# A change to a kernel

A Trainium2 kernel in raw Bass. Each change is traced through the code before it is run; then its result is given, and at the end why.

## The reference

~~~python
import numpy as np
import jax
import jax.numpy as jnp
def _softmax(x, axis=-1):
    return jax.nn.softmax(x, axis=axis)
def _gelu(x):
    return jax.nn.gelu(x, approximate=True)
def _silu(x):
    return jax.nn.silu(x)
def _sigmoid(x):
    return jax.nn.sigmoid(x)
def _layernorm(x, axis=-1, eps=1e-05):
    m = jnp.mean(x, axis=axis, keepdims=True)
    v = jnp.var(x, axis=axis, keepdims=True)
    return (x - m) / jnp.sqrt(v + eps)
def _scatter_add(tgt, idx, src, axis=0):
    return tgt.at[idx].add(src)
def _segment_sum(src, seg, n):
    return jax.ops.segment_sum(src, seg, n)
kernel_name = 'mk_adaln_d1_jaxref_r8_2eb056'
def setup_inputs(seed: int=0):
    np.random.seed(seed)
    _w = jnp.asarray
    def _L0_attn_setup():
        import math
        import jax, jax.numpy as jnp
        import numpy as np
        D_MODEL = 128
        N_HEADS = 16
        D_K = D_MODEL // N_HEADS
        D_C = 32
        B, S = (2, 256)
        key = jax.random.key(seed)
        ks = jax.random.split(key, 7)
        sd = lambda fan_in: 1.0 / math.sqrt(fan_in)
        return {'x': jax.random.normal(ks[0], (B, S, D_MODEL), dtype=jnp.float32), 'W_dq': jax.random.uniform(ks[1], (D_MODEL, D_C), minval=-sd(D_MODEL), maxval=sd(D_MODEL), dtype=jnp.float32), 'W_uq': jax.random.uniform(ks[2], (D_C, N_HEADS * D_K), minval=-sd(D_C), maxval=sd(D_C), dtype=jnp.float32), 'W_dkv': jax.random.uniform(ks[3], (D_MODEL, D_C), minval=-sd(D_MODEL), maxval=sd(D_MODEL), dtype=jnp.float32), 'W_uk': jax.random.uniform(ks[4], (D_C, N_HEADS * D_K), minval=-sd(D_C), maxval=sd(D_C), dtype=jnp.float32), 'W_uv': jax.random.uniform(ks[5], (D_C, N_HEADS * D_K), minval=-sd(D_C), maxval=sd(D_C), dtype=jnp.float32), 'W_o': jax.random.uniform(ks[6], (N_HEADS * D_K, D_MODEL), minval=-sd(N_HEADS * D_K), maxval=sd(N_HEADS * D_K), dtype=jnp.float32)}
    _L0_attn_in = _L0_attn_setup()
    def _L0_ffn_setup():
        import jax, jax.numpy as jnp
        import numpy as np
        B, T, C = (2, 64, 128)
        I = 512
        E = 8
        K = 2
        key = jax.random.key(seed)
        ks = jax.random.split(key, 8)
        s = 0.02
        return {'x': jax.random.normal(ks[0], (B, T, C), jnp.float32), 'Wr1': jax.random.normal(ks[1], (C, C // 4), jnp.float32) * s, 'br1': jnp.zeros((C // 4,), jnp.float32), 'Wr2': jax.random.normal(ks[2], (C // 4, E), jnp.float32) * s, 'br2': jnp.zeros((E,), jnp.float32), 'Ws1': jax.random.normal(ks[3], (C, I), jnp.float32) * s, 'bs1': jnp.zeros((I,), jnp.float32), 'Ws2': jax.random.normal(ks[4], (I, C), jnp.float32) * s, 'bs2': jnp.zeros((C,), jnp.float32), 'We1': jax.random.normal(ks[5], (E, C, I), jnp.float32) * s, 'be1': jnp.zeros((E, I), jnp.float32), 'We2': jax.random.normal(ks[6], (E, I, C), jnp.float32) * s, 'be2': jnp.zeros((E, C), jnp.float32)}
    _L0_ffn_in = _L0_ffn_setup()
    _L0_c = _w((lambda *s: np.random.randn(*s).astype(np.float32) * 0.05)(2, 128))
    _L0_wmod = _w((lambda *s: np.random.randn(*s).astype(np.float32) * 0.05)(128, 6 * 128) * 128 ** (-0.5))
    _d = {'L0_attn_x': _L0_attn_in['x'], 'L0_attn_W_dq': _L0_attn_in['W_dq'], 'L0_attn_W_uq': _L0_attn_in['W_uq'], 'L0_attn_W_dkv': _L0_attn_in['W_dkv'], 'L0_attn_W_uk': _L0_attn_in['W_uk'], 'L0_attn_W_uv': _L0_attn_in['W_uv'], 'L0_attn_W_o': _L0_attn_in['W_o'], 'L0_ffn_Wr1': _L0_ffn_in['Wr1'], 'L0_ffn_br1': _L0_ffn_in['br1'], 'L0_ffn_Wr2': _L0_ffn_in['Wr2'], 'L0_ffn_br2': _L0_ffn_in['br2'], 'L0_ffn_Ws1': _L0_ffn_in['Ws1'], 'L0_ffn_bs1': _L0_ffn_in['bs1'], 'L0_ffn_Ws2': _L0_ffn_in['Ws2'], 'L0_ffn_bs2': _L0_ffn_in['bs2'], 'L0_ffn_We1': _L0_ffn_in['We1'], 'L0_ffn_be1': _L0_ffn_in['be1'], 'L0_ffn_We2': _L0_ffn_in['We2'], 'L0_ffn_be2': _L0_ffn_in['be2'], 'L0_c': _L0_c, 'L0_wmod': _L0_wmod}
    _x0 = _d['L0_attn_x']
    _d['L0_attn_x'] = jax.random.normal(jax.random.fold_in(jax.random.key(seed), 1), (2, 1024, 128), dtype=_x0.dtype)
    del _x0
    return _d
def reference(L0_attn_x, L0_attn_W_dq, L0_attn_W_uq, L0_attn_W_dkv, L0_attn_W_uk, L0_attn_W_uv, L0_attn_W_o, L0_ffn_Wr1, L0_ffn_br1, L0_ffn_Wr2, L0_ffn_br2, L0_ffn_Ws1, L0_ffn_bs1, L0_ffn_Ws2, L0_ffn_bs2, L0_ffn_We1, L0_ffn_be1, L0_ffn_We2, L0_ffn_be2, L0_c, L0_wmod):
    def _L0_attn_ref(x, W_dq, W_uq, W_dkv, W_uk, W_uv, W_o):
        import math
        import jax, jax.numpy as jnp
        import numpy as np
        D_MODEL = 128
        N_HEADS = 16
        D_K = D_MODEL // N_HEADS
        D_C = 32
        B, S = (2, 256)
        Bx, Sx, _ = x.shape
        c_q = x @ W_dq
        Q = (c_q @ W_uq).reshape(Bx, Sx, N_HEADS, D_K)
        c_kv = x @ W_dkv
        K = (c_kv @ W_uk).reshape(Bx, Sx, N_HEADS, D_K)
        V = (c_kv @ W_uv).reshape(Bx, Sx, N_HEADS, D_K)
        scores = jnp.einsum('bqhd,bkhd->bhqk', Q, K) / math.sqrt(D_K)
        causal = jnp.tril(jnp.ones((Sx, Sx), dtype=bool))
        scores = jnp.where(causal, scores, -jnp.inf)
        attn = jax.nn.softmax(scores, axis=-1)
        out = jnp.einsum('bhqk,bkhd->bqhd', attn, V).reshape(Bx, Sx, N_HEADS * D_K)
        return out @ W_o
    def _L0_ffn_ref(x, Wr1, br1, Wr2, br2, Ws1, bs1, Ws2, bs2, We1, be1, We2, be2):
        import jax, jax.numpy as jnp
        import numpy as np
        B, T, C = (2, 64, 128)
        I = 512
        E = 8
        K = 2
        Bb, Tt, Cc = x.shape
        xf = x.reshape(-1, Cc)
        logits = jax.nn.relu(xf @ Wr1 + br1) @ Wr2 + br2
        gates = jax.nn.softmax(logits, axis=-1)
        tg, ti = jax.lax.top_k(gates, K)
        tg = jax.nn.softmax(tg / K, axis=-1)
        out = jax.nn.silu(xf @ Ws1 + bs1) @ Ws2 + bs2
        for e in range(E):
            h = jax.nn.silu(xf @ We1[e] + be1[e]) @ We2[e] + be2[e]
            w = jnp.sum(tg * (ti == e), axis=-1)
            out = out + w[:, None] * h
        return out.reshape(Bb, Tt, Cc)
    x = L0_attn_x
    mod = (_silu(L0_c) @ L0_wmod).reshape(L0_c.shape[0], 6, 1, -1)
    sa, ca, ga, sb, cb, gb = (mod[:, 0], mod[:, 1], mod[:, 2], mod[:, 3], mod[:, 4], mod[:, 5])
    ga = (2 * (ga >= 0) - 1) * jnp.maximum(jnp.abs(ga), 0.25)
    gb = (2 * (gb >= 0) - 1) * jnp.maximum(jnp.abs(gb), 0.25)
    h = _layernorm(x, axis=-1) * (1 + ca) + sa
    x = x + ga * _L0_attn_ref(h, L0_attn_W_dq, L0_attn_W_uq, L0_attn_W_dkv, L0_attn_W_uk, L0_attn_W_uv, L0_attn_W_o)
    h = _layernorm(x, axis=-1) * (1 + cb) + sb
    x = x + gb * _L0_ffn_ref(h, L0_ffn_Wr1, L0_ffn_br1, L0_ffn_Wr2, L0_ffn_br2, L0_ffn_Ws1, L0_ffn_bs1, L0_ffn_Ws2, L0_ffn_bs2, L0_ffn_We1, L0_ffn_be1, L0_ffn_We2, L0_ffn_be2)
    return x
_drawn_inputs = setup_inputs
def setup_inputs(seed=0):
    import zlib
    import numpy as np
    out = dict(_drawn_inputs(seed))
    spreads = {'L0_ffn_br1': (0.0, 2.0),
     'L0_ffn_br2': (0.0, 2.0),
     'L0_ffn_bs1': (0.0, 2.0),
     'L0_ffn_bs2': (0.0, 2.0),
     'L0_ffn_be1': (0.0, 2.0),
     'L0_ffn_be2': (0.0, 2.0)}
    factors = {'L0_attn_W_dq': 8.0,
     'L0_attn_W_uq': 8.0,
     'L0_attn_W_dkv': 8.0,
     'L0_attn_W_uk': 8.0,
     'L0_attn_W_uv': 8.0,
     'L0_attn_W_o': 8.0,
     'L0_ffn_Wr1': 31.125,
     'L0_ffn_Wr2': 15.67,
     'L0_ffn_Ws1': 26.184,
     'L0_ffn_Ws2': 17.798,
     'L0_ffn_We1': 25.163,
     'L0_ffn_We2': 18.665}
    for name, (base, spread) in spreads.items():
        noise = np.random.default_rng([zlib.crc32(name.encode()), seed]).standard_normal(out[name].shape)
        drawn = base * np.exp(spread * noise) if base else spread * noise
        out[name] = jnp.asarray(drawn.astype(out[name].dtype))
    for name, factor in factors.items():
        out[name] = (out[name] * factor).astype(out[name].dtype)
    return out
~~~

## The kernel

This version passes the check below. Parts that the changes do not touch are left out, as marked.

~~~python
from contextlib import ExitStack
import concourse.bass as bass
from concourse import mybir
ALU = mybir.AluOpType
ACT = mybir.ActivationFunctionType
AX_X = mybir.AxisListType.X
F32 = mybir.dt.float32
BF16 = mybir.dt.bfloat16
U32 = mybir.dt.uint32
I32 = mybir.dt.int32
P = 128
LOWEST = -3.0e38
ONES2 = 1.0019378662109375
EPS = 1e-5
HQ = 4
# ... lines 16 to 18 left out
HALF = 512
QW = HQ * HALF
NBUF = 5
def max_units():
    out = []
    for c in range(2):
        for i in range(4 * c, 4 * c + 4):
            w = P * (i - 4 * c + 1)
            n = HALF // w if w < 384 else 1
            if c:
                out += [(c, i, h, 1, 0, HALF, False, 0) for h in range(HQ)]
            out += [(c, i, h, n, HALF * c, w, True, c) for h in range(0, HQ, n)]
    return out
def score_units():
    out = []
    for c in range(2):
        for j in range(4 * c + 4):
            q0 = max(HALF * c, P * j)
            w = HALF * (c + 1) - q0
            n = HALF // w if w < 384 else 1
            out += [(c, j, h, n, q0, w, P * j == q0) for h in range(0, HQ, n)]
    return out
MAXU = max_units()
SCORE = score_units()
NM = len(MAXU)
NU = len(SCORE)
GROUPS = [(c, j) for c in range(2) for j in range(4 * c + 4)]
NG = len(GROUPS)
LAST_MAX = [max(k for k, m in enumerate(MAXU) if m[0] == c) for c in range(2)]
FIRST_SCORE = [min(k for k, u in enumerate(SCORE) if u[0] == c) for c in range(2)]
LAST_SCORE = [max(k for k, u in enumerate(SCORE) if u[0:2] == g) for g in GROUPS]
FIRST_OF = [min(k for k, u in enumerate(SCORE) if u[0:2] == g) for g in GROUPS]
LAST_GROUP = [max(k for k, g in enumerate(GROUPS) if g[0] == c) for c in range(2)]
AHEAD = 20
MAXES_AFTER = [2] * 4 + [3] * 4 + [2] * 2 + [1] * 5 + [2 if g % 4 == 0 else 1 for g in range(28)]
FILL_AFTER = {8: 1, 9: 2, 10: 3}
FILLERS = {(0, k): 2 if k < 3 else 1 for k in (0, 1, 2, 3, 4, 5, 7, 8, 10)}
SPLIT = 5
LAG = 3
OUT = 3
LAST_LAG = 4
BETWEEN = {(0, 3): [("val", 0, 0)], (0, 7): [("val", 1, 0)], (0, 6): [("xturn", 2, 0)], (0, 9): [("xturn", 3, 0)], (0, 11): [("proj", 4, 0)], (0, 14): [("proj", 5, 0)],
           (0, 17): [("proj", 6, 0)], (0, 21): [("proj", 7, 0)], (0, 26): [("val", 2, 0)], (0, 31): [("val", 3, 0)],
           (2, 3): [("mod", 0, 0)], (2, 9): [("gates", 0, 0)]}
LATE = {(3, 10): ("rowmod", 0, 0),
        (4, 18): ("at", 0, 0), (4, 21): ("wo", 0, 0), (4, 24): ("at", 1, 0), (4, 27): ("wo", 1, 0),
        (5, 1): ("x2t", 0, 0), (5, 4): ("rt", 0, 0), (5, 7): ("lg", 0, 0), (5, 18): ("pf", 0, 0),
        (5, 24): ("x2t", 1, 0), (5, 27): ("rt", 1, 0), (5, 31): ("lg", 1, 0), (6, 3): ("pf", 1, 0),
        (7, 20): ("at", 2, 0), (7, 23): ("wo", 2, 0), (7, 33): ("x2t", 2, 0), (7, 36): ("rt", 2, 0)}
SPARE_BANK = {(kind, g, 0) for kind in ("at", "wo", "x2t", "rt", "lg", "pf") for g in range(2)}
UPS = [("up", c, f) for c in range(4) for f in range(4)]
DOWNS = [("down", c, i) for c in range(4) for i in range(4)]
ON_ACT = {("gates", 0, 0), ("proj", 4, 0), ("proj", 5, 0), ("proj", 6, 0), ("proj", 7, 0), *(("val", g, 0) for g in range(4)), ("at", 0, 0), ("at", 1, 0), ("at", 3, 0), ("at", 3, 1), ("x2t", 0, 0), ("x2t", 1, 0), ("x2t", 3, 0), ("x2t", 3, 1), ("rt", 0, 0), ("rt", 1, 0), ("rt", 3, 0), ("rt", 3, 1), *UPS}
TILES = [9, 8, 22]
FIRST_TILE = [0, 9, 17]
ROUTED = 39
FIRST_DOWN = 14
STEP_OF = {("at", 0): 0, ("at", 1): 0, ("wo", 0): 1, ("wo", 1): 2, ("root", 0): 3, ("root", 1): 4, ("x2t", 0): 5,
           ("x2t", 1): 5, ("rt", 0): 6, ("rt", 1): 6, ("lg", 0): 7, ("lg", 1): 7, ("pick", 0): 8, ("pf", 0): 9}
THIRD_AT = {"lg": 0, "pf": 1}
LISTS = {2: (1, (0, 1)), 3: (1, (2,)), 4: (1, (3,)), 10: (2, (0,)), 11: (2, (1,)), 12: (2, (2,)), 13: (2, (3,))}
FIRST_LIST = (3, 5, 7, 9)
NOT_IN_RING = ("score", "weigh", "xturn", "begin", "first", "head", "tail", "root", "pick", "list", "odds")
SEND_LAG, SEND_EVERY = 3, 4
NORM_AT = 6
VALUES_AT = 13
def attention_order(tasks):
    order = []
    maxes = [(t, k) for t in range(tasks) for k in range(NM)]
    turns = []
    outs = []
    group = 0
    def turn_due():
        for x in turns:
            x[0] -= 1
        while turns and turns[0][0] <= 0:
            order.append(("turn", *turns.pop(0)[1]))
    def next_max():
        turn_due()
        if maxes:
            t, k = maxes.pop(0)
            order.append(("max", t, k))
            order.extend(BETWEEN.get((t, k), []))
            if k in LAST_MAX:
                turns.append([SPLIT, (t, LAST_MAX.index(k))])
    for _ in range(AHEAD):
        next_max()
    for g in range(tasks * NU):
        order.append(("score", g // NU, g % NU))
        if (g // NU, g % NU) in LATE:
            order.append(LATE[g // NU, g % NU])
        for _ in range(MAXES_AFTER[g] if g < len(MAXES_AFTER) else 1):
            next_max()
        while group < tasks * NG:
            single = group < NG or group >= NG * (tasks - 1)
            pair = 1 if single else 2
            lag = LAG if group < NG * (tasks - 1) else LAST_LAG
            if NU * (group // NG) + LAST_SCORE[group % NG + pair - 1] > g - lag:
                break
            for k in range(group % NG, group % NG + pair):
                order.append(("weigh", group // NG, k))
                if k in LAST_GROUP:
                    outs.append((g + OUT + (group // NG == tasks - 1) + 2 * (group // NG == tasks - 2 and k == NG - 1),
                                 (group // NG, LAST_GROUP.index(k))))
            group += pair
        while outs and outs[0][0] <= g:
            order.append(("out", *outs.pop(0)[1]))
    while group < tasks * NG:
        order.append(("weigh", group // NG, group % NG))
        if group % NG in LAST_GROUP:
            outs.append((0, (group // NG, LAST_GROUP.index(group % NG))))
        group += 1
    order += [("out", *x) for _, x in outs[:-1]]
    order += [("begin", 0, 0), ("half", 3, 0), ("half", 3, 1), ("first", 0, 0), UPS[0], UPS[1]]
    for i in range(ROUTED):
        order.append(("head", i, 0))
        order += [(kind, 3, h) for (kind, h), step in STEP_OF.items() if step == i]
        order += [(kind, 2, 0) for kind, step in THIRD_AT.items() if step == i]
        if i in LISTS:
            order += [("list", LISTS[i][0], part) for part in LISTS[i][1]]
        if i + 2 < len(UPS):
            order.append(UPS[i + 2])
        if 0 <= i - FIRST_DOWN < len(DOWNS):
            order.append(DOWNS[i - FIRST_DOWN])
        if i == ROUTED - 4:
            order.append(("odds", 0, 0))
        order.append(("tail", i, 0))
    return order
def unit_banks(units, turned_out):
    last_of, held, prior = {}, [], []
    last, chain, ring = False, 0, 0
    after = units.index(turned_out)
    lent = None
    for a, (kind, t, k) in enumerate(units):
        last = last or kind == "half"
        if last:
            b = (3, 0, 2)[chain % 3]
            chain += 1
        elif (kind, t, k) in SPARE_BANK:
            b = 4
        elif kind in ("proj", "val"):
            b = 5
        elif a > after:
            b = 1 + a % 2
            lent = lent or last_of[0]
        else:
            b = ring % 3
            ring += 1
        held.append(b)
        prior.append(last_of.get(b))
        last_of[b] = (kind, t, k)
        if not last:
            turned = last_of.get(1)
    return held, prior, turned, lent
def span(g, h):
    return (4 * g + 2 * h, 2) if g == 3 else (4 * g, 4)
def adaln_layer(nc, x, cT, wmod, wdqT, wdkvT, wuq, wuk, wuv, wo, wr1, br1, wr2, br2,
                ws1, ws2, bs2, we1, we2, be2, b1T, out):
    B, S, C = x.shape
    assert (B, S, C) == (2, 1024, 128)
    NT = B * S // P
    NE = we1.shape[0]
    FF = ws1.shape[1]
    NF = FF // P
    NQ = 16 // HQ
    T = B * NQ
    ORDER = attention_order(T)
    AUX = [x for x in ORDER if x[0] not in NOT_IN_RING
           and (x[0] != "down" or x[2] == 3)]
    HELD, PRIOR, LAST_TURN, LOAN = unit_banks(AUX, ("turn", T - 1, 1))
    WIDE = next(NU * t + k for kind, t, k in ORDER[ORDER.index(("turn", T - 1, 1)):] if kind == "score")
    PLACE = {x: a for a, x in enumerate(AUX)}
    BY_ACT = [x for x in AUX if x in ON_ACT]
    BY_DVE = [x for x in AUX if x not in ON_ACT]
    LENT, BACK, task = {}, {}, None
    for kind, t, k in ORDER:
        if kind == "out" and k == 0:
            task = t
        elif (kind, t, k) in SPARE_BANK:
            LENT[kind, t, k] = task
            BACK[task + 1] = (kind, t, k)
    FREED = {x: n + 1 for units in (BY_ACT, BY_DVE) for n, x in enumerate(units)}
    DIAGONAL = [(t, k) for t in range(T) for k in range(NM) if MAXU[k][6]]
    RING = 3
    NLOAD = 9
    TOK = B * S
    SLOTS = S * B
    REGION = SLOTS // P + 1
    SPARE = ROUTED - SLOTS * 2 // P
    ROWW = C + 1
    XR = 16
    ROWS = 16
    ROUND = 1.5 * 2 ** 23
    FREE = 8
    with ExitStack() as ctx:
        def sb(name, shape, dt):
            return ctx.enter_context(nc.sbuf_tensor(name, shape, dt))
        def sem(name):
            return ctx.enter_context(nc.semaphore(name))
        sc = ctx.enter_context(nc.psum_tensor("sc", [P, RING, 512], F32))
        mx = ctx.enter_context(nc.psum_tensor("mx", [P, RING, 512], F32))
        oacc = ctx.enter_context(nc.psum_tensor("oacc", [P, 2, 512], F32))
        aux = mx[:, 1:3, :]
        bank = [sc[:, 0, :], sc[:, 1, :], sc[:, 2, :], mx[:, 0, :]]
        unit = [(mx[:, 0, :], mx[:, 1, :], mx[:, 2, :], sc[:, 2, :], oacc[:, 0, :], oacc[:, 1, :])[b] for b in HELD]
        x_sb = sb("x_sb", [P, NT, C], F32)
        cT_sb = sb("cT_sb", [P, B], F32)
        cs = sb("cs", [P, B], F32)
        csB = sb("csB", [P, B, P], F32)
# ... lines 228 to 240 left out
        after = sb("after", [P, HQ, P], BF16)
        later = sb("later", [P, HALF], F32)
        masked = sb("masked", [P, 2, HALF], F32)
# ... lines 244 to 263 left out
        pr = sb("pr", [P, NBUF, HQ, HALF], F32)
# ... lines 265 to 274 left out
        raw = [attn[:, 4 * k:4 * k + 4, :].rearrange("p n c -> p (n c)") for k in (2, 3)] + [
            hT[:, HALF * k:HALF * k + HALF] for k in range(2)]
        gsgn, gabs = (raw[k].rearrange("p (k b c) -> p k b c", k=2, b=B) for k in range(2))
        ones3 = pr[0:3, NBUF - 1, 0, 0:HALF // 2].bitcast(BF16)
        aT = [hT[:, 1024:1536], hT[:, 1536:2048], hT[:, 1536:2048], osb[:, 0, :]]
        sT = [[pr[:, c, f, :] for f in range(NF)] for c in range(4)]
# ... lines 281 to 294 left out
        hid = pr[:, 4, 0:2, :]
        scales = pr[:, 0:2, :, :].rearrange("p a h (m c) -> p (a h m) c", c=P)[:, 0:24, :].rearrange(
# ... lines 297 to 327 left out
        pastw = sb("pastw", [P, max(TILES), NE], F32)
        tile_e = sb("tile_e", [P, max(TILES)], F32)
        tile_q = sb("tile_q", [P, max(TILES)], F32)
        tile_i = sb("tile_i", [P, ROUTED], I32)
        tile_r = sb("tile_r", [P, ROUTED], I32)
        rowz = sb("rowz", [P, NE], I32)
        idle = sb("idle", [P, 256], F32)
        bcur = sb("bcur", [P, FREE, NF], F32)
        turned = sb("turned", [P, 2], F32)
        sh_up = sb("sh_up", [P, FF], F32)
        sh_dn = sb("sh_dn", [P, NF, C], F32)
        NH = HQ * NQ
        kd = nc.dram_tensor("k_parts", [B, NQ, DK, 3, HQ, S], BF16, kind="Internal").ap()
        qd = nc.dram_tensor("q_parts", [B, 2, 3, NQ, DK, HQ, HALF], BF16, kind="Internal").ap()
        q0 = nc.dram_tensor("first_q_parts", [3, DK, HQ, HALF], BF16, kind="Internal").ap()
        xd = nc.dram_tensor("slot_rows", [(NE * REGION + SPARE) * P, ROWW], F32, kind="Internal").ap()
        yd = nc.dram_tensor("token_results", [2 * TOK + (NE + SPARE) * P, C], F32, kind="Internal").ap()
        names = """x_in0 x_in1 x_in2 x_in3 c_in wm_in0 wm_in1 wq_in wo_in w2_in k_out q_out parts_out0 parts_out1 ones_out first_q first_k s_in0 s_in1 s_in2 negrow y_out ew_in
            rows_in0 rows_in1 rows_in2 rows_in3 rows_in4 rows_in5 rows_in6 rows_in7 rows_in8 rows_in9 rows_in10 rows_in11 rows_in12 rows_in13 rows_in14 rows_in15
            y_stored0 y_stored1 y_stored2 y_stored3 y_stored4 y_stored5 y_stored6 y_stored7 y_stored8 y_stored9 y_stored10 y_stored11 y_stored12 y_stored13 y_stored14 y_stored15 y0_ready
            blank_ready filled rowz_ready x3_ready sent0 sent1 sent2 sent3 odd_sent2 odd_sent3 rowi_ready list_ready tile_ready
            shift_ready yk_in0 yk_in1 yk_in2 yk_in3 bg_ready chosen_ready rowmod_ready h2_ready
            xt_ready xt_done up_w down_w hid_ready y_done
            const_ready pad_ready chain_v chain_p chain_a cs_ready csb_ready comp_ready wqkv_ready mod_ready mod_done r1b_ready ones_ready
            var_ready std_ready xn_ready xT_ready hT_ready qk_ready hi_ready r1_ready mid_ready lo_ready lo1_ready
            sel_ready rows_ready rows_out aux_ready aux_free negm_ready neg3_ready score_ready exp_done
            vb_ready pv_done o_done var2_ready
            xn2_ready gx_ready up_ready dn_ready acc_done y_ready wog_ready
            act_free rowm_ready gs_ready scale0_ready scale1_ready sum_ready""".split()
        s = {n: sem(n) for n in names}
        x_in = [s[f"x_in{k}"] for k in range(4)]
        parts_out = [s["parts_out0"], s["parts_out1"]]
        s_in = [s[f"s_in{k}"] for k in range(3)]
        rows_in = [s[f"rows_in{k}"] for k in range(XR)]
        sent = [s[f"sent{k}"] for k in range(4)]
        sent_by = {g: (sent[g], s[f"odd_sent{g}"]) for g in (2, 3)}
        y_stored = [s[f"y_stored{k}"] for k in range(ROWS)]
        yk_in = [s[f"yk_in{k}"] for k in range(4)]
        block = ctx.enter_context(nc.Block())
        QK = [(0, 0, 0), (0, 1, 0), (0, 1, 1), (0, 0, 1)] + [(1, kq, half) for half in range(2) for kq in range(2)]
        qk_bank = [bank[2], oacc[:, 0, :], mx[:, 2, :], bank[2]]
        picks = pr[:, 0, :, :].rearrange("p h n -> p (h n)").bitcast(BF16)[:, 0:2 * 3 * HQ * CROSS].rearrange(
            "p (s a h r) -> p s a h r", s=2, a=3, h=HQ)
        rows_bank = [mx[:, 0:2, :], oacc[:, 0:2, :], sc[:, 0:2, :], mx[:, 0:2, :]]
        STATS = [slice(0, 4), slice(4, 8), slice(8, 16)]
        def freed(x):
            return (s["act_free"] if x in ON_ACT else s["aux_free"], FREED[x])
        def score_bank(g):
            return bank[(WIDE + (g - WIDE) % 4) % 3 if (g - WIDE) % 4 < 3 else 3] if g >= WIDE else bank[g % RING]
        def place_of(t):
            return (t + 1) % 3, t // NQ, t % NQ
        def low_done(n):
            return (s["lo1_ready"], 1) if n == 1 else (s["lo_ready"], max(n, 1))
        def part_done(part, n):
            return low_done(n) if part == 2 else ((s["hi_ready"], s["mid_ready"])[part], n + 1)
        @block.sync
        def _(sp):
# ... lines 385 to 395 left out
            for r3 in range(3):
                sp.dma_start(S3[CROSS:CROSS + 3, r3, 0, :].rearrange("r (m n) -> r m n", n=HALF),
                             ones3.unsqueeze(1).broadcast_to([3, HQ * S // HALF, HALF])).then_inc(s["ones_out"], 16)
            def store_first():
                cols = slice(HALF, S)
                for part in range(3):
                    for kq in (1, 0):
                        sp.wait_ge(*part_done(part, QK.index((0, kq, 1))))
                        dst = q0[part] if kq else kd[0, 0, :, part, :, cols]
                        sp.dma_start(dst, parts[0:HQ * DK, kq, part, cols]).then_inc(s[("k_out", "q_out")[kq]], 16)
            def load_first():
# ... lines 407 to 411 left out
                load_k(0, slice(HALF, S), s["first_k"])
            def store_parts(b):
                u0 = 0 if b else 1
                for part in range(3):
                    sp.wait_ge(*part_done(part, QK.index((b, 0, 1))))
                    sp.dma_start(kd[b, u0:NQ, :, part, :, :].rearrange("u d h n -> (u d) h n"),
                                 parts[DK * HQ * u0:P, 0, part, b * S:(b + 1) * S]).then_inc(parts_out[b], 16)
                for part in range(3):
                    sp.wait_ge(*part_done(part, QK.index((b, 1, 1))))
                    for c in range(2):
                        cols = slice(b * S + HALF * c, b * S + HALF * c + HALF)
# ... lines 423 to 436 left out
            def load(t):
                r3, b, _ = place_of(t)
                sp.wait_ge(parts_out[b], 16 * 9)
                if t >= 3:
                    sp.wait_ge(s["score_ready"], NU * (t - 2))
# ... lines 442 to 470 left out
            sp.wait_ge(s["score_ready"], NU * (T - 1))
# ... lines 472 to 475 left out
            def load_rows(i):
# ... lines 477 to 486 left out
                at = sp.value_load(tile_r[0:1, i:i + 1], min_val=0, max_val=P * (NE * REGION + SPARE - 1))
                sp.dma_start(xrow[:, i % XR, :], xd[bass.ds(at, P), :]).then_inc(rows_in[i % XR], 16)
# ... lines 489 to 494 left out
            for e in range(NE):
                at = sp.value_load(rowz[0:1, e:e + 1], min_val=0, max_val=P * (NE * REGION - 1))
                sp.dma_start(xd[bass.ds(at, P), :], junk[:, e, :]).then_inc(s["filled"], 16)
# ... lines 498 to 510 left out
        @block.gpsimd
        def _(pool):
# ... lines 513 to 518 left out
            chained(pool.affine_select(out=ident[:, :], in_=ident[:, :], compare_op=ALU.not_equal, fill=1.0,
                                       base=0, pattern=[[-1, P]], channel_multiplier=1))
            pool.tensor_copy(identb[:, :], ident[:, :]).then_inc(s["const_ready"], 1)
            chained(pool.memset(after[:, :, :], 0.0))
            pool.affine_select(out=after[:, :, :], in_=after[:, :, :], compare_op=ALU.is_ge, fill=LOWEST,
                               base=0, pattern=[[0, HQ], [1, P]], channel_multiplier=-1).then_inc(s["const_ready"], 1)
            chained(pool.memset(later[:, :], 0.0))
            pool.affine_select(out=later[:, HALF - P:HALF], in_=later[:, HALF - P:HALF], compare_op=ALU.is_ge,
                               fill=LOWEST, base=0, pattern=[[-1, P]], channel_multiplier=1).then_inc(s["const_ready"], 1)
            pool.memset(mxp[:, :, :, :, :], LOWEST).then_inc(s["const_ready"], 1)
            pool.iota(iota8[:, :], pattern=[[1, NE]], base=0, channel_multiplier=0,
# ... lines 530 to 556 left out
            chained(pool.memset(vb[:, :, :, :, :], 0.0))
            chained(pool.memset(vb[:, :, :, :, DK:DK + 1], 1.0))
            chained(pool.memset(ones[:, :], 1.0))
            chained(pool.memset(chosen[:, 0:NE], 0.0))
            chained(pool.memset(upper[:, :], 1.0))
            chained(pool.affine_select(out=upper[:, :], in_=upper[:, :], compare_op=ALU.is_ge, fill=0.0,
                                       base=-1, pattern=[[1, P]], channel_multiplier=-1))
            chained(pool.memset(upto[:, :, :], 1.0))
            chained(pool.affine_select(out=upto[:, :, :], in_=upto[:, :, :], compare_op=ALU.is_ge, fill=0.0,
                                       base=0, pattern=[[1, NE], [-1, NE]], channel_multiplier=0))
            chained(pool.iota(carry[:, :], pattern=[[REGION * P, NE]], base=0, channel_multiplier=0,
                              allow_small_or_imprecise_dtypes=True))
            chained(pool.iota(at_e[:, :], pattern=[[REGION, NE + 1]], base=0, channel_multiplier=0,
                              allow_small_or_imprecise_dtypes=True))
            pool.iota(numt[:, :], pattern=[[1, max(TILES)]], base=0, channel_multiplier=0,
                      allow_small_or_imprecise_dtypes=True).then_inc(s["tile_ready"], 1)
            def junk_rows():
                chained(pool.memset(junk[:, :, :], 0.0))
                chained(pool.iota(junki[:, :, C], pattern=[[P, NE + SPARE]], base=2 * TOK, channel_multiplier=1))
                pool.sem_inc(s["blank_ready"], 1)
            def split_max(t, c):
                pool.wait_ge(s["negm_ready"], 2 * t + c + 1)
                chained(pool.tensor_copy(neg3[:, c, 0, :], negm[:, c, :]))
                chained(pool.tensor_tensor(negr[:, c, :], negm[:, c, :], neg3[:, c, 0, :], ALU.subtract))
                chained(pool.tensor_copy(neg3[:, c, 1, :], negr[:, c, :]))
                pool.tensor_tensor(neg3[:, c, 2, :], negr[:, c, :], neg3[:, c, 1, :],
                                   ALU.subtract).then_inc(s["neg3_ready"], 1)
            def values(t):
                _, b, u = place_of(t)
                pool.wait_ge(*freed(("val", 2 * b + 1, 0)))
                if t >= 2:
                    pool.wait_ge(s["pv_done"], NG * (t - 1))
                src = valt[:, 8 * b:8 * b + 8, HQ * DK * u:HQ * DK * u + HQ * DK]
                pool.tensor_copy(vb[:, t % 2, :, :, 0:DK],
                                 src.rearrange("p j (h d) -> p j h d", h=HQ)).then_inc(s["vb_ready"], 1)
            def gate_step(step):
                if step == 0:
                    pool.wait_ge(*freed(("gates", 0, 0)))
                    chained(pool.tensor_scalar(gsgn, gabs, 0.0, 2.0, ALU.is_ge, ALU.mult))
                elif step == 1:
                    chained(pool.tensor_scalar(gsgn, gsgn, -1.0, None, ALU.add))
                elif step == 2:
                    chained(pool.tensor_tensor(gabs, gabs, gsgn, ALU.mult))
                elif step == 3:
                    chained(pool.tensor_scalar(gabs, gabs, 0.25, None, ALU.max))
                elif step == 4:
                    chained(pool.tensor_tensor(gB[:, :, :, :], gabs, gsgn, ALU.mult))
                elif step == 5:
                    pool.wait_ge(s["wo_in"], 16)
                    for b in range(B):
                        ins = pool.tensor_tensor(wog[:, b, :], wo_sb[:, :], gB[:, 0, b, :], ALU.mult)
                    ins.then_inc(s["wog_ready"], 1)
                else:
# ... lines 610 to 612 left out
            def second_rstd(g):
                ns = slice(4 * g, 4 * g + 4)
                pool.wait_ge(s["var2_ready"], g + 1)
# ... lines 616 to 626 left out
            def scaled_rows(g):
# ... lines 628 to 634 left out
                pool.iota(rowski[:, g % 2, :, :, C], pattern=[[2, 4], [1, 2]], base=8 * g, channel_multiplier=2 * NT)
# ... lines 636 to 652 left out
            def two_ago_landed(sem, count):
                if len(flying) == 2:
                    pool.wait_ge(*flying.pop(0))
                flying.append((sem, count))
# ... lines 657 to 672 left out
            gates = []
            turned_rows = 0
            for kind, t, k in ORDER:
                if kind == "max" and k == 0 and t < 2:
                    values(t)
                elif kind == "max" and k in LAST_MAX:
                    split_max(t, LAST_MAX.index(k))
                    turned_rows += 1
                elif kind == "proj":
                    residue(t)
                    if t > 4:
                        low(t - 1, raw[(t - 1) % 4])
                elif kind == "val" and t == 2:
                    low(7, raw[3])
                elif kind == "rowmod":
                    pool.wait_ge(s["neg3_ready"], turned_rows)
                    chained(pool.memset(r1T[32:33, :], 1.0))
                    pool.sem_inc(s["pad_ready"], 1)
                elif kind == "gates":
                    gates = list(range(7))
                elif kind == "wo" and t < 2:
                    norms.append((t, -18 * t))
                elif kind == "x2t" and t >= 2 and k == t - 2:
                    hidden_rows(t)
                    if t == 2:
                        add_bias(t)
                elif kind == "score":
                    if k == VALUES_AT and 2 <= t + 1 < T:
                        values(t + 1)
                    if t == T - 1 and k == 2:
                        junk_rows()
                    if gates:
                        gate_step(gates.pop(0))
                    for g, step in norms:
                        if step == NORM_AT:
                            second_rstd(g)
                        elif NORM_AT < step <= NORM_AT + 3:
                            refine(g)
                        elif NORM_AT + 3 < step <= NORM_AT + 7:
                            second_normal(4 * g + step - NORM_AT - 4)
                        elif step == NORM_AT + 9:
                            scaled_rows(g)
                        elif step == NORM_AT + 11:
                            second_rows(g)
                        elif step == NORM_AT + 13:
                            first_rows(g)
                        elif step == NORM_AT + 15:
                            add_bias(g)
                    norms = [(g, step + 1) for g, step in norms if step < NORM_AT + 15]
                    at = NU * t + k
                    if sends and sends[0][0] <= at:
                        pool.wait_ge(s["score_ready"], at)
                        send(*sends.pop(0)[1])
                elif kind == "pf" and t < 2:
                    first = max([at + SEND_LAG] + [x[0] + SEND_EVERY for x in sends])
                    sends += [(first + SEND_EVERY * m, (t, m // 2, m % 2)) for m in range(8)]
                elif kind == "pf" and t == 2:
                    sends += [(0, (t, m // 2, m % 2)) for m in range(8)]
                elif kind == "pf":
# ... lines 732 to 738 left out
        @block.scalar
        def _(act):
# ... lines 741 to 772 left out
            def rows_out(n):
                kq, h = n % 2, n // 2 * 2
                act.wait_ge(s["rows_ready"], n + 1)
                dst = (S3[0:CROSS, 1, 0, :].rearrange("r (h n) -> r h n", h=HQ)[:, h:h + 2, 0:HALF],
# ... lines 777 to 802 left out
            def exps(t, k):
                c, j, h, n, q0, w, _ = SCORE[k]
                g = NU * t + k
                group = NG * t + GROUPS.index((c, j))
                if h == 0 and group >= NBUF:
                    act.wait_ge(s["pv_done"], group - NBUF + 1)
                act.wait_ge(s["score_ready"], g + 1)
                src = score_bank(g)[:, 0:n * w].rearrange("p (h n) -> p h n", h=n)
                at = q0 - HALF * c
                act.activation(pr[:, group % NBUF, h:h + n, at:at + w], src, ACT.Exp,
                               scale=float(DK) ** -0.5).then_inc(s["exp_done"], 1)
            def o_out(t, c):
                act.wait_ge(s["pv_done"], NG * t + LAST_GROUP[c] + 1)
                if t >= 1:
                    act.wait_ge(s["aux_ready"], PLACE["out", t - 1, c] + 1)
                for cols in ([slice(0, 256), slice(256, 512)] if (t, c) == (T - 1, 1) else [slice(0, 512)]):
                    act.activation(osb[:, c, cols], oacc[:, c, cols], ACT.Copy).then_inc(s["o_done"], 1)
# ... lines 820 to 865 left out
            for kind, t, k in ORDER:
                if kind == "score":
                    exps(t, k)
                    if weighed and weighed[0][0] <= NU * t + k:
                        o_out(*weighed.pop(0)[1])
                    at = NU * t + k
# ... lines 872 to 882 left out
                elif kind == "weigh" and k in LAST_GROUP:
                    weighed.append((at + 1, (t, LAST_GROUP.index(k))))
                elif kind == "out" and weighed and weighed[0][1] == (t, k):
                    o_out(*weighed.pop(0)[1])
                elif (kind, t, k) in ON_ACT:
                    a = PLACE[kind, t, k]
                    if kind == "at":
# ... lines 890 to 928 left out
        @block.vector
        def _(dve):
# ... lines 931 to 1035 left out
            def second_var(g):
# ... lines 1037 to 1040 left out
                dve.tensor_tensor(var[:, ns], mv[:, ns, 1], eps[:, ns], ALU.add).then_inc(s["var2_ready"], 1)
            def second_rstd(g, rounds=3):
                ns = slice(4 * g, 4 * g + 4)
                if rounds > 1:
                    dve.wait_ge(s["var2_ready"], g + 1)
# ... lines 1046 to 1082 left out
            def max_unit(t, k, a):
                c, i, h, n, _, w, diagonal, place = MAXU[k]
                dve.wait_ge(s["aux_ready"], a + 1)
                if diagonal:
                    d = DIAGONAL.index((t, k))
                    if d >= 2:
                        dve.wait_ge(*freed(("max", *DIAGONAL[d - 2])))
                    for m in range(n):
                        ins = dve.tensor_tensor_reduce(
                            masked[:, d % 2, w * m:w * m + w], unit[a][:, w * m:w * m + w], later[:, HALF - w:HALF],
# ... lines 1093 to 1153 left out
            def tile_list(p, part):
                n, at = TILES[p], FIRST_TILE[p]
# ... lines 1156 to 1161 left out
                elif part == 1:
# ... lines 1163 to 1165 left out
                    chained(dve.tensor_tensor(past[:, 0:n, :], numt[:, 0:n].unsqueeze(2).broadcast_to([P, n, NE]),
                                              ends_e[:, :].unsqueeze(1).broadcast_to([P, n, NE]), ALU.is_ge))
                elif part == 2:
# ... lines 1169 to 1173 left out
                    dve.tensor_scalar(tile_r[:, at:at + n], tile_q[:, 0:n], float(P), None,
                                      ALU.mult).then_inc(s["list_ready"], 1)
                else:
                    chained(dve.tensor_reduce(tile_e[:, 0:n], past[:, 0:n, :], AX_X, ALU.add))
                    chained(dve.tensor_scalar(tile_i[:, at:at + n], tile_e[:, 0:n], float(NE - 1), None, ALU.min))
# ... lines 1179 to 1183 left out
            def shared_out(c, a):
# ... lines 1185 to 1189 left out
                dve.wait_ge(*freed(("down", c, 3)))
# ... lines 1191 to 1194 left out
            def up_copy(i):
                if i == 0:
                    dve.wait_ge(s["ew_in"], 16 * (NF + 1))
                    dve.wait_ge(s["pv_done"], NG * T)
# ... lines 1199 to 1223 left out
            for kind, t, k in ORDER:
# ... lines 1225 to 1227 left out
                if kind == "max":
                    max_unit(t, k, a)
                    if k in LAST_MAX:
                        maxima(t, LAST_MAX.index(k))
# ... lines 1232 to 1254 left out
                elif kind == "at":
                    attn_turned(t, a)
                elif kind == "wo":
                    second_x(t, k, a)
                    if t < 2:
                        norms.append((t, 0))
# ... lines 1261 to 1274 left out
                elif kind == "lg":
                    logits_out(t, k, a)
                    if t < 2:
                        bests.append((t, 0))
# ... lines 1279 to 1286 left out
                elif kind == "pf":
                    slots_of(t, a)
                    if t < 2:
                        slots.append((t, 0))
                elif kind == "list":
                    tile_list(t, k)
                elif kind == "score" and t == T - 1 and k in FIRST_LIST:
                    tile_list(0, FIRST_LIST.index(k))
# ... lines 1295 to 1298 left out
                elif kind == "begin":
                    experts.append(expert(0))
# ... lines 1301 to 1303 left out
                elif kind == "first":
                    experts.append(expert(1))
# ... lines 1306 to 1309 left out
                elif kind == "head":
                    if t + 2 < ROUTED:
                        experts.append(expert(t + 2))
# ... lines 1313 to 1315 left out
                elif kind == "down" and k == 3:
# ... lines 1317 to 1347 left out
        @block.tensor
        def _(pe):
# ... lines 1350 to 1397 left out
            def pick_rows(n, parts_of):
                kq, h = n % 2, n // 2 * 2
                for part in parts_of:
                    for m in range(2):
                        ins = pe.matmul(rows_bank[n][0:CROSS, m, :], picks[:, kq, part, h + m, :],
                                        parts[:, kq, part, 0:HALF], start=(part == 0), stop=(part == 2))
# ... lines 1404 to 1426 left out
            def ring_free(a):
                if AUX[a] in LENT:
                    pe.wait_ge(s["o_done"], 2 * LENT[AUX[a]] + 1)
# ... lines 1430 to 1454 left out
            def max_scores(t, k, a):
                c, i, h0, n, k0, w, diagonal, _ = MAXU[k]
# ... lines 1457 to 1465 left out
                if t == 0 and c and diagonal:
                    pe.wait_ge(s["first_k"], 48)
                dst = unit[a]
                for m in range(n):
                    q = QW * (i // 4) + HALF * (h0 + m) + P * (i % 4)
# ... lines 1471 to 1475 left out
            def turn_max(t, c, a):
                pe.wait_ge(s["neg3_ready"], 2 * t + c + 1)
                ring_free(a)
                pe.transpose(unit[a][0:3 * HQ * 4, 0:64].bitcast(BF16),
                             neg3[:, c, :, :].rearrange("p a c -> p (a c)"), identb[:, :]).then_inc(s["aux_ready"], 1)
            def score_unit(t, k):
                c, j, h0, n, q0, w, diagonal = SCORE[k]
                r3, _, _ = place_of(t)
                g = NU * t + k
                if g == WIDE + RING:
                    pe.wait_ge(*freed(LOAN))
                elif g >= RING:
                    pe.wait_ge(s["exp_done"], g - (RING if g < WIDE + RING else RING + 1) + 1)
                if g == 0:
                    pe.wait_ge(s["ones_out"], 48)
                    pe.wait_ge(s["hT_ready"], 4)
                    pe.wait_ge(s["r1_ready"], 4)
                if k == FIRST_SCORE[c]:
                    pe.wait_ge(s["negrow"], 16 * (2 * t + c + 1))
                dst = score_bank(g)
                for m in range(n):
                    kk = S * (h0 + m) + P * j
                    q = QW * c + HALF * (h0 + m) + q0 - HALF * c
                    ins = pe.matmul(dst[:, w * m:w * m + w], S3[0:CROSS + 3, r3, 0, kk:kk + P],
                                    S3[0:CROSS + 3, r3, 1, q:q + w], start=(m == 0), stop=True,
                                    skip_group_check=(m > 0))
                if diagonal:
                    ins = pe.matmul(dst[:, 0:n * w].rearrange("p (h n) -> p h n", h=n)[:, :, 0:P], identb[:, :],
                                    after[:, 0:n, :], start=False, stop=True, skip_group_check=True)
                ins.then_inc(s["score_ready"], 1)
            def weigh(t, k):
                c, j = GROUPS[k]
                at = max(HALF * c, P * j) - HALF * c
                group = NG * t + k
                pe.wait_ge(s["exp_done"], NU * t + LAST_SCORE[k] + 1)
                if k == 0:
                    pe.wait_ge(s["vb_ready"], t + 1)
                if j == 0 and t >= 1:
                    pe.wait_ge(s["o_done"], 2 * t + c - 1)
                elif j == 0 and c == 1:
                    pe.wait_ge(*freed(("val", 3, 0)))
                if k == 0 and t in BACK:
                    pe.wait_ge(*freed(BACK[t]))
                for h in range(HQ):
                    ins = pe.matmul(oacc[VW * h:VW * h + VW, c, at:HALF], vb[:, t % 2, j, h, :],
                                    pr[:, group % NBUF, h, at:HALF], start=(j == 0), stop=(j == 4 * c + 3))
                ins.then_inc(s["pv_done"], 1)
            def turn_out(t, c, a):
                pe.wait_ge(s["o_done"], 2 * t + c + 1)
                ring_free(a)
                for i in range(4):
                    ins = pe.transpose(unit[a][:, P * i:P * i + P], osb[:, c, P * i:P * i + P], ident[:, :])
                ins.then_inc(s["aux_ready"], 1)
            def turn_half(h, a):
                pe.wait_ge(s["exp_done"], NU * T)
                pe.wait_ge(s["o_done"], 2 * T + h)
                ring_free(a)
                for i in range(2):
                    at = P * (2 * h + i)
                    ins = pe.transpose(unit[a][:, P * i:P * i + P], osb[:, 1, at:at + P], ident[:, :])
                ins.then_inc(s["aux_ready"], 1)
# ... lines 1537 to 1550 left out
            def output_project(g, h, a):
                n, w = span(g, h)
                pe.wait_ge(s["wog_ready"], 1)
                pe.wait_ge(*freed(("at", g, h)))
                ring_free(a)
                for i in range(w):
                    at = P * (n + i) - 512 * g
                    ins = pe.matmul(unit[a][:, P * i:P * i + P], aT[g][:, at:at + P], wog[:, g // 2, :],
# ... lines 1559 to 1592 left out
            def down(c, i):
                a = PLACE["down", c, 3]
# ... lines 1595 to 1629 left out
            def down_tile(i):
                pe.wait_ge(s["hid_ready"], i + 1)
                pe.wait_ge(s["down_w"], i + 1)
                if i == 0:
                    pe.wait_ge(s["o_done"], 2 * T + 1)
# ... lines 1635 to 1642 left out
            def fill(dst, n):
                for _ in range(n):
                    pe.matmul(dst, identb[:, :], parts[:, 0, 0, 0:HALF], start=True, stop=True)
            pe.wait_ge(s["mod_done"], 1)
            pe.wait_ge(s["r1_ready"], 4)
            for kind, t, k in ORDER:
                a = PLACE.get((kind, t, k))
                if kind == "max":
                    max_scores(t, k, a)
                    fill(sc[:, 2, :], FILLERS.get((t, k), 0))
# ... lines 1653 to 1664 left out
                elif kind == "score":
                    score_unit(t, k)
                    if NU * t + k in FILL_AFTER:
                        pe.wait_ge(*freed(("val", 3, 0)))
                        fill(oacc[:, 1, :], FILL_AFTER[NU * t + k])
# ... lines 1670 to 1675 left out
                elif kind == "at":
# ... lines 1677 to 1685 left out
                elif kind == "pf":
# ... lines 1687 to 1689 left out
                elif kind == "down":
                    down(t, k)
# ... lines 1692 to 1720 left out
def kernel(**inputs):
# ... lines 1722 to 1739 left out
    for name, v in data.items():
        v = _np.ascontiguousarray(v)
        arrays[f"in_{name}"] = v
        args.append(nc.dram_tensor(f"in_{name}", v.shape, _mybir.dt.from_np(v.dtype), kind="ExternalInput").ap())
# ... lines 1744 to 1747 left out
~~~

## The check

Each version is built for the chip and then run in the instruction-level simulator with its race detector on. The run must end, and the outputs must be finite and agree with the reference within bounds. A version can fail by a data race, a semaphore race, a deadlock, NaN or inf, wrong values, a read of memory that it has not written, or a refusal by the build. The simulator fills memory that was never written with NaN and refuses most reads of bytes that still belong to an earlier tile.

## Change 1, to the kernel above

~~~diff
--- before.py
+++ after.py
@@ -54,7 +54,8 @@
 FILL_AFTER = {8: 1, 9: 2, 10: 3}
 FILLERS = {(0, k): 2 if k < 3 else 1 for k in (0, 1, 2, 3, 4, 5, 7, 8, 10)}
 SPLIT = 5
-LAG = 3
+LAG = 4
+CUT = tuple(range(1, 7))
 OUT = 3
 LAST_LAG = 4
 BETWEEN = {(0, 3): [("val", 0, 0)], (0, 7): [("val", 1, 0)], (0, 6): [("xturn", 2, 0)], (0, 9): [("xturn", 3, 0)], (0, 11): [("proj", 4, 0)], (0, 14): [("proj", 5, 0)],
@@ -198,6 +199,7 @@
             LENT[kind, t, k] = task
             BACK[task + 1] = (kind, t, k)
     FREED = {x: n + 1 for units in (BY_ACT, BY_DVE) for n, x in enumerate(units)}
+    CUTS = [(t, k) for t in CUT for k in range(NG) if SCORE[FIRST_OF[k]][6]]
     DIAGONAL = [(t, k) for t in range(T) for k in range(NM) if MAXU[k][6]]
     RING = 3
     NLOAD = 9
@@ -351,7 +353,7 @@
             const_ready pad_ready chain_v chain_p chain_a cs_ready csb_ready comp_ready wqkv_ready mod_ready mod_done r1b_ready ones_ready
             var_ready std_ready xn_ready xT_ready hT_ready qk_ready hi_ready r1_ready mid_ready lo_ready lo1_ready
             sel_ready rows_ready rows_out aux_ready aux_free negm_ready neg3_ready score_ready exp_done
-            vb_ready pv_done o_done var2_ready
+            vb_ready pv_done o_done var2_ready cut_done
             xn2_ready gx_ready up_ready dn_ready acc_done y_ready wog_ready
             act_free rowm_ready gs_ready scale0_ready scale1_ready sum_ready""".split()
         s = {n: sem(n) for n in names}
@@ -581,6 +583,13 @@
                 chained(pool.tensor_copy(neg3[:, c, 1, :], negr[:, c, :]))
                 pool.tensor_tensor(neg3[:, c, 2, :], negr[:, c, :], neg3[:, c, 1, :],
                                    ALU.subtract).then_inc(s["neg3_ready"], 1)
+            def cut(t, k):
+                c, j = GROUPS[k]
+                at = max(HALF * c, P * j) - HALF * c
+                block = pr[:, (NG * t + k) % NBUF, :, at:at + P]
+                pool.wait_ge(s["exp_done"], NU * t + LAST_SCORE[k] + 1)
+                pool.affine_select(out=block, in_=block, compare_op=ALU.is_ge, fill=0.0, base=0,
+                                   pattern=[[0, HQ], [1, P]], channel_multiplier=-1).then_inc(s["cut_done"], 1)
             def values(t):
                 _, b, u = place_of(t)
                 pool.wait_ge(*freed(("val", 2 * b + 1, 0)))
@@ -697,6 +706,9 @@
                     if t == 2:
                         add_bias(t)
                 elif kind == "score":
+                    for group in range(NG):
+                        if (t, group) in CUTS and LAST_SCORE[group] == k:
+                            cut(t, group)
                     if k == VALUES_AT and 2 <= t + 1 < T:
                         values(t + 1)
                     if t == T - 1 and k == 2:
@@ -1499,7 +1511,7 @@
                     ins = pe.matmul(dst[:, w * m:w * m + w], S3[0:CROSS + 3, r3, 0, kk:kk + P],
                                     S3[0:CROSS + 3, r3, 1, q:q + w], start=(m == 0), stop=True,
                                     skip_group_check=(m > 0))
-                if diagonal:
+                if diagonal and t not in CUT:
                     ins = pe.matmul(dst[:, 0:n * w].rearrange("p (h n) -> p h n", h=n)[:, :, 0:P], identb[:, :],
                                     after[:, 0:n, :], start=False, stop=True, skip_group_check=True)
                 ins.then_inc(s["score_ready"], 1)
@@ -1508,6 +1520,8 @@
                 at = max(HALF * c, P * j) - HALF * c
                 group = NG * t + k
                 pe.wait_ge(s["exp_done"], NU * t + LAST_SCORE[k] + 1)
+                if (t, k) in CUTS:
+                    pe.wait_ge(s["cut_done"], CUTS.index((t, k)) + 1)
                 if k == 0:
                     pe.wait_ge(s["vb_ready"], t + 1)
                 if j == 0 and t >= 1:
~~~

### Trace

1. The diff, in order.
 - `LAG = 3` becomes 4: moves every "weigh" before the last task one score later, and the "out" units with it. `CUT = (1..6)` is new.
 - `CUTS`: a list of (task, group) pairs whose first unit is diagonal.
 - `cut_done`: a new semaphore.
 - `cut(t, k)`: a GpSimd `affine_select` in place on `pr[:, group % NBUF, :, at:at+P]`, waiting on `exp_done`.
 - The GpSimd "score" branch calls `cut` at each group's last unit.
 - `score_unit`: the matmul adding `after` (the LOWEST triangle) is skipped for tasks 1 to 6.
 - `weigh`: a wait on `cut_done`.

2. Shapes. SCORE for c=0: widths 512, 384, 256, 128 give 4, 4, 2, 1 units, 11 in all. For c=1, j=0..4 take 4 each, j=5 takes 4, j=6 takes 2 and j=7 takes 1: 27. So NU=38 and NG=12. T = 2*4 = 8. Groups 0 to 3 and 8 to 11 are diagonal, so CUTS has 6*8 = 48 entries.

3. LAG and the `pr` ring. Can an exp wait on a weigh that stands behind it? The exp of group G needs `pv_done` to reach G-4, that is weigh(G-5). In a middle task that weigh may be paired with G-4. Between the last unit of G-4 and the first unit s of G stand three groups, at fewest 4+2+1 = 7 units, so G-4 ends at s-8 or earlier. With lag 4 the pair is issued after score s-4 at the latest. PE needs exp s only for score s+3. The order has no cycle here.

4. LAG and the lent bank `oacc[:, 0, :]`. Pair (2,3) ends at score 10, so it is weighed after score 14 and its out is due at 14+3 = 17. The LATE unit ("at",0,0) follows score 18 of task 4, so `out` of task 4 still comes first and LENT stays 4, with the wait `o_done` >= 9. For task 5, pf at score 18 likewise follows out at 17. Weigh(5,0) now follows score 11, after ("lg",0,0) at score 7, which is what BACK[5] names. The last unit lent after task 5's out is pf(1) at (6,3), before weigh(6,0) after score 11. ScalarE's `weighed` entry from after score 14 is released after exp 15. These placements hold.

5. LAG at the first task. The fills after scores 8, 9 and 10 write `oacc[:, 1, :]`. Group 4, the first weigh there, ends at score 14 and is weighed after 18. PE issues the fills first, and the matmul with `start=(j == 0)` overwrites. This closes.

6. Order of `cut_done`. CUTS is sorted by task and then group. GpSimd walks "score" in order and calls `cut` where `LAST_SCORE[group] == k`, also ascending: (1,0) at k=3, (1,1) at 7, (1,2) at 9, (1,3) at 10, (1,8) at 30, and so on to (6,11) at 37. `weigh` waits for index + 1: 1 for (1,0), 9 for (2,0), 48 for (6,11). Increments come from one engine. The counts agree.

7. Accesses to the block. ScalarE writes `pr`; `cut` waits `exp_done` >= NU*t+LAST_SCORE+1, which covers all heads. PE waits for `cut_done` before reading. The next exp into this slot waits for `pv_done` of that weigh, so it follows the cut too. GpSimd touches SBUF only, which the Trainium skill allows (only PSUM is closed to it). No race appears.

8. Can `cut` stall GpSimd into a cycle? It waits for an exp whose score precedes it in ORDER. That score needs `negrow`, reached through `split_max` and the turn, both placed earlier. The exp needs older weighs, whose cuts stand earlier on GpSimd. `values(t+1)` at k=13 waits for weighs of task t-1, issued at about k=3 of task t. No cycle.

9. The mask's sense. `pattern=[[0, HQ], [1, P]], channel_multiplier=-1` keeps where query minus key is at least 0, the same triangle as `after`. Partitions are keys. The `at` offset equals that of `weigh`. Correct positions, fill 0.0.

10. What does Exp now receive above the diagonal? Before, `after` added -3.0e38, so the exponential gave 0. The subtracted maximum comes from units that mask the diagonal with `later`, so it is the maximum over causal keys only. A future key can exceed it, and nothing bounds by how much.

11. Size of that excess. `W_dq` is uniform with variance 1/(3*128), times 8 squared; h has unit variance, so c_q has variance about 64/3 = 21. Through `W_uq` with variance 64/(3*32) per entry over 32 terms: 21*21 = about 455 for Q, and the same for K. A dot product over 8 entries divided by sqrt(8) has standard deviation about 455. Query 0 of a batch has one causal key; of the following 127 keys in its block, many exceed it by hundreds. fp32 exp overflows above about 88. So ScalarE writes +inf into `pr` in the first diagonal block of each of tasks 1 to 6, and in many later rows.

12. Does the select remove it? `affine_select` replaces with a constant, so if it is a true select the block reaching PE holds 0.0 and the output stays finite. The printed lines do not show whether the simulator accepts a non-finite instruction result; the Trainium skill does not say. The skill gives Exp of +Inf as +Inf.

13. Weighing. Order, counts and slots close. The riskiest item is the unmasked Exp: infinities are certain on every schedule, in scratch memory, and are later overwritten. The check names NaN or inf as a failure class, and the removed addition was what kept the infinities out. The forecast is inf written by Exp before the cut, with a pass possible if only the final outputs are examined.

Verdict before the run: it produces NaN or inf (chance of passing: 35 in 100).

### Result

The version produced NaN or inf.

~~~text
NonfiniteError: dt.float32@sc_set+1024:[[1536, 128], [1, 512]]_acted has 361 nonfinite elements, 0.55084228515625%
~~~

## Trying a fix

Steps 10 to 13 found it: the message's 361 nonfinite elements bear the suffix `_acted` on `sc_set`, so they are ScalarE's `Exp` results from score bank `sc`. A repair must bound `Exp`'s input on ScalarE; `cut` comes too late, and restoring the `after` matmul would undo the change.

~~~diff
--- before.py
+++ after.py
@@ -57,4 +57,5 @@
 LAG = 4
 CUT = tuple(range(1, 7))
+CEIL = 64.0
 OUT = 3
 LAST_LAG = 4
@@ -201,4 +202,5 @@
     FREED = {x: n + 1 for units in (BY_ACT, BY_DVE) for n, x in enumerate(units)}
     CUTS = [(t, k) for t in CUT for k in range(NG) if SCORE[FIRST_OF[k]][6]]
+    CEILED = [(t, k) for t in CUT for k in range(NU) if SCORE[k][6]]
     DIAGONAL = [(t, k) for t in range(T) for k in range(NM) if MAXU[k][6]]
     RING = 3
@@ -337,4 +339,5 @@
         bcur = sb("bcur", [P, FREE, NF], F32)
         turned = sb("turned", [P, 2], F32)
+        ceil_sb = sb("ceil_sb", [P, 2], F32)
         sh_up = sb("sh_up", [P, FF], F32)
         sh_dn = sb("sh_dn", [P, NF, C], F32)
@@ -354,5 +357,5 @@
             var_ready std_ready xn_ready xT_ready hT_ready qk_ready hi_ready r1_ready mid_ready lo_ready lo1_ready
             sel_ready rows_ready rows_out aux_ready aux_free negm_ready neg3_ready score_ready exp_done
-            vb_ready pv_done o_done var2_ready cut_done
+            vb_ready pv_done o_done var2_ready cut_done ceil_ready ceil_done
             xn2_ready gx_ready up_ready dn_ready acc_done y_ready wog_ready
             act_free rowm_ready gs_ready scale0_ready scale1_ready sum_ready""".split()
@@ -529,4 +532,6 @@
                                fill=LOWEST, base=0, pattern=[[-1, P]], channel_multiplier=1).then_inc(s["const_ready"], 1)
             pool.memset(mxp[:, :, :, :, :], LOWEST).then_inc(s["const_ready"], 1)
+            pool.memset(ceil_sb[:, 0:1], CEIL).then_inc(s["ceil_ready"], 1)
+            pool.memset(ceil_sb[:, 1:2], CEIL * float(DK) ** -0.5).then_inc(s["ceil_ready"], 1)
             pool.iota(iota8[:, :], pattern=[[1, NE]], base=0, channel_multiplier=0,
                       allow_small_or_imprecise_dtypes=True).then_inc(s["const_ready"], 1)
@@ -814,5 +819,5 @@
             act.activation(turned[:, 0:1], ident[:, 0:1], ACT.Exp)
             def exps(t, k):
-                c, j, h, n, q0, w, _ = SCORE[k]
+                c, j, h, n, q0, w, diagonal = SCORE[k]
                 g = NU * t + k
                 group = NG * t + GROUPS.index((c, j))
@@ -822,6 +827,13 @@
                 src = score_bank(g)[:, 0:n * w].rearrange("p (h n) -> p h n", h=n)
                 at = q0 - HALF * c
-                act.activation(pr[:, group % NBUF, h:h + n, at:at + w], src, ACT.Exp,
-                               scale=float(DK) ** -0.5).then_inc(s["exp_done"], 1)
+                dst = pr[:, group % NBUF, h:h + n, at:at + w]
+                if diagonal and t in CUT:
+                    act.wait_ge(s["ceil_ready"], 2)
+                    act.activation(dst, src, ACT.Relu, bias=ceil_sb[:, 0:1], scale=-1.0).then_inc(s["ceil_done"], 1)
+                    act.wait_ge(s["ceil_done"], CEILED.index((t, k)) + 1)
+                    act.activation(dst, dst, ACT.Exp, bias=ceil_sb[:, 1:2],
+                                   scale=-float(DK) ** -0.5).then_inc(s["exp_done"], 1)
+                else:
+                    act.activation(dst, src, ACT.Exp, scale=float(DK) ** -0.5).then_inc(s["exp_done"], 1)
             def o_out(t, c):
                 act.wait_ge(s["pv_done"], NG * t + LAST_GROUP[c] + 1)
~~~

`Relu` gives max(64 - x, 0), so `Exp` sees at most 64/sqrt(8), about 22.6, and stays finite; causal scores near or below zero keep their value. `ceil_done` orders the two ScalarE passes, and `exp_done` follows both. New risks are 8 bytes per partition, two semaphores, a subtracted maximum that is too low by over 64, and a lag or cut fault that the infinity hid. A pass is likely. Chance of passing: 79 in 100.

The patched version failed with a data race.

~~~text
RaceCondition: Serialization hazard (Pool instruction with Q7 core 2 writing SBUF partitions 32-47 then Pool instruction with Q7 core 0 writing SBUF partitions 32-47): the earlier instruction is Pool instruction #114 and engine Pool is only synchronized with Pool instructions through #112 when the current instruction issues; two Q7 cores both reading, or both writing, the same 16 SBUF partitions at the same time can corrupt data and hang the Pool engine (seen on trn2 hardware). Make the Pool engine wait for the earlier instruction's completion before it issues the current one.
Earlier instruction:
[cut]
~~~

### A second try, on top of the first

The first fault is gone from the report; another one now shows: Pool instruction #114 writes partitions 32-47 with core 2, then core 0 writes them, synchronized only through #112. Cores count from an operand's start partition, so `pool.memset(r1T[32:33, :], 1.0)` uses core 0 there, the only such printed write. ORDER puts "rowmod" right after score 10 of task 3, where `cut(3, 3)` runs, since `LAST_SCORE[3]` is 10. #114 is thus likely that `affine_select`, though the message is cut. The wait on `neg3_ready` covers Pool instructions only up to the last `split_max`; change 1's unchained `cut` set this off. A repair can make Pool wait for the select. Waiting inside `cut` covers every later Pool instruction, left-out ones included; a wait in "rowmod" would cover only those from there on, and only against the cuts issued by then.

~~~diff
--- before.py
+++ after.py
@@ -596,4 +596,5 @@
                 pool.affine_select(out=block, in_=block, compare_op=ALU.is_ge, fill=0.0, base=0,
                                    pattern=[[0, HQ], [1, P]], channel_multiplier=-1).then_inc(s["cut_done"], 1)
+                pool.wait_ge(s["cut_done"], CUTS.index((t, k)) + 1)
             def values(t):
                 _, b, u = place_of(t)
~~~

After each `cut`, Pool now waits for the same count that `weigh` uses, so the memset of `r1T` issues only once core 2 has finished. The awaited select is already issued on the same engine and depends on nothing later, so no cycle is added. The remaining risk is a different fault that the race hid, in later tasks or in the final values; #114 being another instruction is less likely. Chance of passing: 84 in 100.

The patched version passed the check.

The run confirms that both faults are gone in the simulator; the patched version was not run on a chip. The select and lag 4 stay. The wait stands after 48 cuts although the report names one pair, so it adds more order than that pair needs; one wait in "rowmod" (not run) is the narrower place. "must bound `Exp`'s input on ScalarE" is too narrow: VectorE can write PSUM too. Naming #114 rests on left-out Pool lines.

## Why change 1 failed

The simulator refuses a non-finite activation result, as its message shows, even in scratch that a later `affine_select` would set to 0.0. Before the change the `after` matmul put the mask in ahead of `Exp`.

The second rule concerns Pool. Its Q7 cores are counted from the start partition of the operand, so a one-partition write that starts at partition 32 and a full-height write use different cores on the same partitions. Program order does not hold the second core back; a wait that covers the first instruction's completion, or an explicit drain, does. The waits already there sufficed while no select stood between the last `split_max` and "rowmod".

On a chip (not run) the Trainium skill's ScalarE page gives Exp of +Inf as +Inf. If the select is a true one, it would discard the infinities. The hazard between two Pool cores is real on trn2.

The trace in hindsight. The forecast was right about the infinities, and steps 10 and 11 decided it. Step 12's doubt, whether the simulator "accepts a non-finite instruction result", is settled for an activation result: it does not, even in scratch. Step 7 is false where it ends "No race appears": it followed the block of `pr` through ScalarE and PE, but did not compare `cut` with the other Pool instructions around it. Step 13 is false on the same point where it says that "Order, counts and slots close" and holds a pass possible: the first patch left the order of `cut` and "rowmod" as it was, so the race stood in change 1 too. The passing run of the patched version bears out the lag and cut order in steps 3 to 6 and the absence of a cycle in step 8. Step 10 rested partly on left-out lines, since `maxima` and the load of `negrow` are not printed.

To carry over. When a causal mask is moved from before Exp to after it, check whether the subtracted maximum also covers the masked keys. If it does not, size the excess against fp32 exp's limit, because this simulator rejects a non-finite activation result even when a later instruction would overwrite it. When the mask becomes a new Pool instruction, also compare its start partition with those of the Pool instructions before and after it that touch the same partitions, in whatever tensor, with no wait between.
